# A change to a kernel

A Trainium2 kernel in raw Bass. Each change is traced through the code before it is run; then its result is given, and at the end why.

## The inputs

The reference program's inputs, by name, type and shape:

~~~text
L0_attn_a_x: float32 [4, 512, 128]
L0_attn_a_q_w: float32 [16, 64, 128]
L0_attn_a_q_b: float32 [16, 1, 64]
L0_attn_a_k_w: float32 [16, 64, 128]
L0_attn_a_k_b: float32 [16, 1, 64]
L0_attn_a_v_w: float32 [16, 64, 128]
L0_attn_a_v_b: float32 [16, 1, 64]
L0_attn_a_l_w: float32 [128, 1024]
L0_attn_a_l_b: float32 [1, 128]
L0_attn_b_w_attn: float32 [384, 128]
L0_attn_b_w_proj: float32 [128, 128]
L0_ffn_Wr: float32 [128, 16]
L0_ffn_Wg: float32 [16, 128, 64]
L0_ffn_Wu: float32 [16, 128, 64]
L0_ffn_Wd: float32 [16, 64, 128]
L0_ffn_Sg: float32 [128, 128]
L0_ffn_Su: float32 [128, 128]
L0_ffn_Sd: float32 [128, 128]
L1_attn_a_slope_rate: float32 [8, 1, 1]
L1_attn_a_qkvu_w: float32 [512, 128]
L1_attn_a_qkvu_b: float32 [512]
L1_attn_a_out_w: float32 [128, 128]
L1_attn_a_out_b: float32 [128]
L1_attn_a_theta: float32 [8, 1, 16]
L1_attn_b_w_norm_in: float32 [128]
L1_attn_b_w_norm_out: float32 [128]
L1_attn_b_router_w1: float32 [128, 64]
L1_attn_b_router_w2: float32 [64, 3]
L1_attn_b_router_b2: float32 [3]
L1_attn_b_ttt_w1: float32 [128, 32]
L1_attn_b_ttt_b1: float32 [32]
L1_attn_b_ttt_w2: float32 [32, 32]
L1_attn_b_ttt_b2: float32 [32]
L1_attn_b_lambdas: float32 [8]
L1_attn_b_slr_wq1: float32 [128, 32]
L1_attn_b_slr_wq2: float32 [128, 32]
L1_attn_b_slr_wk1: float32 [128, 32]
L1_attn_b_slr_wk2: float32 [128, 32]
L1_attn_b_slr_wv: float32 [128, 32]
L1_attn_b_slr_wo: float32 [32, 128]
L1_attn_b_slr_lam: float32 []
L1_attn_b_landmarks: float32 [64, 128]
L1_attn_b_mix_w: float32 [256, 128]
L1_attn_b_bus_compress: float32 [128, 128]
L1_attn_b_bus_expand: float32 [128, 128]
L1_attn_b_bus_publish: float32 [128, 128]
L1_ffn_W1: float32 [512, 128]
L1_ffn_b1: float32 [512]
L1_ffn_W2: float32 [128, 512]
L1_ffn_b2: float32 [128]
L2_attn_a_Wq: float32 [128, 128]
L2_attn_a_bq: float32 [128]
L2_attn_a_Wk: float32 [128, 128]
L2_attn_a_bk: float32 [128]
L2_attn_a_Wv: float32 [128, 128]
L2_attn_a_bv: float32 [128]
L2_attn_a_Wo: float32 [128, 128]
L2_attn_a_bo: float32 [128]
L2_attn_a_beta: float32 [1]
L2_attn_b_in_proj_w: float32 [512, 128]
L2_attn_b_conv_w: float32 [256, 4]
L2_attn_b_conv_b: float32 [256]
L2_attn_b_x_proj_w: float32 [96, 256]
L2_attn_b_dt_proj_w: float32 [256, 64]
L2_attn_b_dt_proj_b: float32 [256]
L2_attn_b_A_log: float32 [256, 16]
L2_attn_b_D: float32 [256]
L2_attn_b_out_proj_w: float32 [128, 256]
L2_ffn_gate_w: float32 [8, 128]
L2_ffn_gate_b: float32 [8]
L2_ffn_w1: float32 [8, 128, 176]
L2_ffn_b1: float32 [8, 176]
L2_ffn_w3: float32 [8, 128, 176]
L2_ffn_b3: float32 [8, 176]
L2_ffn_w2: float32 [8, 176, 128]
L2_ffn_b2: float32 [8, 128]
L2_ffn_sw1: float32 [128, 176]
L2_ffn_sb1: float32 [176]
L2_ffn_sw3: float32 [128, 176]
L2_ffn_sb3: float32 [176]
L2_ffn_sw2: float32 [176, 128]
L2_ffn_sb2: float32 [128]
L3_attn_a_qkv_w: float32 [128, 384]
L3_attn_a_qkv_b: float32 [384]
L3_attn_a_out_w: float32 [128, 128]
L3_attn_a_out_b: float32 [128]
L3_attn_b_in_proj_w: float32 [128, 512]
L3_attn_b_conv_w: float32 [256, 1, 4]
L3_attn_b_conv_b: float32 [256]
L3_attn_b_x_proj_w: float32 [256, 96]
L3_attn_b_dt_proj_w: float32 [64, 256]
L3_attn_b_dt_proj_b: float32 [256]
L3_attn_b_A_log: float32 [256, 16]
L3_attn_b_D_param: float32 [256]
L3_attn_b_out_proj_w: float32 [256, 128]
L3_ffn_wf: float32 [128, 128]
L3_ffn_uf: float32 [128, 128]
L3_ffn_bf: float32 [128]
L3_ffn_wi: float32 [128, 128]
L3_ffn_ui: float32 [128, 128]
L3_ffn_bi: float32 [128]
L3_ffn_wc: float32 [128, 128]
L3_ffn_uc: float32 [128, 128]
L3_ffn_bc: float32 [128]
L3_ffn_wo: float32 [128, 128]
L3_ffn_uo: float32 [128, 128]
L3_ffn_bo: float32 [128]
L3_ffn_in_c: float32 [128]
~~~

## The kernel

This version passes the check below. Parts that the changes do not touch are left out, as marked.

~~~python
from contextlib import ExitStack
import numpy as np
import concourse.bass as bass
from concourse import mybir
F32 = mybir.dt.float32
BF16 = mybir.dt.bfloat16
ALU = mybir.AluOpType
ACT = mybir.ActivationFunctionType
AX = mybir.AxisListType
B, S, D = 4, 512, 128
P = 128
TT = S // P
# ... lines 13 to 17 left out
        self.sem, self.per = sem, per
    def at(self, b, k):
        return b * self.per + k
# ... lines 21 to 52 left out
    def w(self, group, name, lo=0, hi=None):
        at, rows, width = self.columns[group][name]
        hi = width if hi is None else hi
        return self.weights[group][0:rows, at + lo:at + hi]
    def all_rows(self, group, name):
        at, _, width = self.columns[group][name]
# ... lines 59 to 63 left out
def normalise(nc, core, name):
    L = Layer(nc, name, core, [],
              centred=B,
              square=B,
              kept=B,
              var=B,
              eps=B,
              rstd=B,
# ... lines 72 to 74 left out
    with L.ctx:
        centred, square = L.sb("centred", [P, B, S]), L.sb("square", [P, B, S])
        small = L.sb("small", [P, 2, B, TT])
        diag = L.sb("diag", [P, B, TT, P])
# ... lines 79 to 90 left out
                        pe.wait_ge(L["square"].sem, L["square"].at(0, b + 1))
# ... lines 92 to 94 left out
                        mm.then_inc(L["var"].sem, 1)
                    b = step - 3
                    if b >= 0:
                        pe.wait_ge(L["diag"].sem, L["diag"].at(0, b + 1))
                        pe.wait_ge(L["kept"].sem, L["kept"].at(0, b + 1))
                        pe.matmul(banks[:, b, :], core.w("const", "ones"), diag[:, b, :, :], start=True, stop=True)\
                            .then_inc(L["spread"].sem, 1)
# ... lines 102 to 105 left out
                    act.activation(square[:, b, :], banks[:, b, :], ACT.Square).then_inc(L["square"].sem, 1)
# ... lines 107 to 111 left out
                        dve.wait_ge(L["square"].sem, L["square"].at(0, b + 1))
# ... lines 113 to 115 left out
                        dve.wait_ge(L["var"].sem, L["var"].at(0, b + 1))
                        dve.tensor_scalar(small[:, 0, b, :], ps_var[:, b, 0:TT], LN_EPS, None, ALU.add)\
                            .then_inc(L["eps"].sem, 1)
                    b = step - 2
                    if 0 <= b < B:
                        dve.wait_ge(L["rstd"].sem, L["rstd"].at(0, b + 1))
                        dve.tensor_tensor(diag[:, b, :, :], eye.unsqueeze(1).to_broadcast([P, TT, P]),
                                          small[:, 1, b, :].unsqueeze(2).to_broadcast([P, TT, P]), ALU.mult)\
                            .then_inc(L["diag"].sem, 1)
# ... lines 125 to 127 left out
                        dve.wait_ge(L["spread"].sem, L["spread"].at(0, b + 1))
# ... lines 129 to 133 left out
                    pool.wait_ge(L["eps"].sem, L["eps"].at(0, b + 1))
                    pool.tensor_tensor(small[:, 1, b, :], small[:, 0, b, :], core.w("const", "minus_half", 0, TT), ALU.pow)\
                        .then_inc(L["rstd"].sem, 1)
    L.close()
class NextNorm:
# ... lines 139 to 142 left out
        self.L, self.banks, self.steps, self.last = L, banks, steps, last
# ... lines 144 to 160 left out
    def centre(self, pe, b):
        L, n = self.L, b - self.first
        if not self.last:
            pe.wait_ge(L["done"].sem, L["done"].at(0, self.steps * (b + 1)))
        pe.wait_ge(self.xn.sem, self.xn.at(0, self.free(b)))
        pe.matmul(self.bank(b), L.core.w("const", "centre"), L.core.x[:, b * S:(b + 1) * S], start=True, stop=True,
                  skip_group_check=True).then_inc(self.centred.sem, 1)
    def square(self, act, b):
        n = b - self.first
        act.wait_ge(self.centred.sem, self.centred.at(0, n + 1))
        act.wait_ge(self.var_in.sem, self.var_in.at(0, n))
        act.activation(self.square_sb[:, :], self.bank(b), ACT.Square).then_inc(self.squared.sem, 1)
    def keep(self, dve, b):
        n = b - self.first
        dve.wait_ge(self.squared.sem, self.squared.at(0, n + 1))
        dve.wait_ge(self.xn.sem, self.xn.at(0, self.free(b)))
        dve.tensor_copy(self.kept[:, (b - self.first) % len(self.banks), :], self.bank(b)).then_inc(self.copied.sem, 1)
    def var(self, pe, b):
        n = b - self.first
        pe.wait_ge(self.squared.sem, self.squared.at(0, n + 1))
        pe.wait_ge(self.copied.sem, self.copied.at(0, n + 1))
        for t in range(TT):
            mm = pe.matmul(self.bank(b)[:, t:t + 1], self.square_sb[:, t * P:(t + 1) * P],
                           self.L.core.w("const", "mean", 0, 1), start=True, stop=True, skip_group_check=True)
        mm.then_inc(self.var_in.sem, 1)
    def eps(self, dve, b):
        n = b - self.first
        dve.wait_ge(self.var_in.sem, self.var_in.at(0, n + 1))
        dve.wait_ge(self.powered.sem, self.powered.at(0, n))
        dve.tensor_scalar(self.small[:, 0, :], self.bank(b)[:, 0:TT], LN_EPS, None, ALU.add).then_inc(self.eps_in.sem, 1)
    def rstd(self, pool, b):
        n = b - self.first
        pool.wait_ge(self.eps_in.sem, self.eps_in.at(0, n + 1))
        pool.wait_ge(self.diag_in.sem, self.diag_in.at(0, n))
        pool.tensor_tensor(self.small[:, 1, :], self.small[:, 0, :], self.L.core.w("const", "minus_half", 0, TT), ALU.pow)\
            .then_inc(self.powered.sem, 1)
    def diag(self, dve, b):
        n = b - self.first
        dve.wait_ge(self.powered.sem, self.powered.at(0, n + 1))
        dve.wait_ge(self.spread_in.sem, self.spread_in.at(0, n))
        dve.tensor_tensor(self.diag_sb[:, :, :], self.L.core.w("const", "eye").unsqueeze(1).to_broadcast([P, TT, P]),
                          self.small[:, 1, :].unsqueeze(2).to_broadcast([P, TT, P]), ALU.mult)\
            .then_inc(self.diag_in.sem, 1)
    def spread(self, pe, b):
        n = b - self.first
        pe.wait_ge(self.diag_in.sem, self.diag_in.at(0, n + 1))
        pe.wait_ge(self.eps_in.sem, self.eps_in.at(0, n + 1))
        pe.matmul(self.bank(b), self.L.core.w("const", "ones"), self.diag_sb[:, :, :], start=True, stop=True,
                  skip_group_check=True).then_inc(self.spread_in.sem, 1)
    def scale(self, dve, b):
        n = b - self.first
        dve.wait_ge(self.copied.sem, self.copied.at(0, n + 1))
        dve.wait_ge(self.spread_in.sem, self.spread_in.at(0, n + 1))
        dve.tensor_tensor(self.L.core.xn[:, b * S:(b + 1) * S], self.kept[:, (b - self.first) % len(self.banks), :], self.bank(b), ALU.mult)\
            .then_inc(self.xn.sem, 1)
HEADS, HD = 16, 64
def query_softmax_attention(nc, core, name, inner):
# ... lines 218 to 221 left out
    L = Layer(nc, name, core, ["mha"], **NextNorm.SIGNALS,
              v_ps=2 * TT * B, v_sb=2 * TT * B, qk_ps=2 * GROUPS, qk_sb=2 * GROUPS,
              scores=STEPS, top=STEPS, shift=STEPS, probs=2 * STEPS, inverse=STEPS, vs=STEPS,
              ctx_ps=STEPS, ctx_sb=GROUPS, joined=GROUPS, done=GROUPS)
    with L.ctx:
        w = lambda n, lo, hi: core.w("mha", n, lo, hi)
        scale = float(HD) ** -0.5
# ... lines 229 to 235 left out
        ps_ctx, misc, last = L.ps("ps_ctx", [P, S]), L.ps("misc", [P, 2, S]), L.ps("last", [P, S])
        nx = NextNorm(L, last[:, :], steps=PAIRS)
# ... lines 238 to 460 left out
    L = Layer(nc, name, core, [group], **NextNorm.SIGNALS, **NextNorm.LAST,
              logits=1, route=23, expd=1, turned=1, parts_in=1, weights=B, weights_in=B,
              up=N, first=N, product=N, silu=N, spread=B * routed, hidden=B * routed, down=N, added=B, cast=4, done=B)
# ... lines 464 to 481 left out
        nx = NextNorm(L, aux[:, :])
        late = NextNorm(L, out[:, 0, :], last=True)
# ... lines 484 to 498 left out
                pe.wait_ge(L["in_xn"].sem, L["in_xn"].at(0, 1))
# ... lines 500 to 508 left out
                pe.wait_ge(L["in_xn"].sem, L["in_xn"].at(0, 1))
# ... lines 510 to 525 left out
        def spread(pe, n):
            b, m = tile_of(n)
            pe.wait_ge(L["parts_in"].sem, L["parts_in"].at(0, 1))
            pe.wait_ge(L["hidden"].sem, L["hidden"].at(0, routed_before(n)))
            pe.matmul(psc[:, :], pick16[:, m * P:(m + 1) * P], part_rows[:, b * S:(b + 1) * S], start=True, stop=True)\
                .then_inc(L["spread"].sem, 1)
# ... lines 532 to 585 left out
            dve.wait_ge(L["spread"].sem, L["spread"].at(0, routed_before(n) + 1))
# ... lines 587 to 778 left out
KJ, KG = 4, 4
KEPT, RECENT = 391, 64
DROPPED = S - KEPT
# ... lines 782 to 790 left out
def keep_attention(nc, core, name, inner, last_in):
# ... lines 792 to 794 left out
    L = Layer(nc, name, core, ["keep", "bitffn"], **NextNorm.SIGNALS, **NextNorm.LAST, eye16=1, later16=1, blank=3, rowsum=2, total=1, gamma=2, scaled=2, rounded=2, clipped=2, ones_first=1, ones_rows=2 * B - 1, v_one=1,
              front=2 * B, high=2 * B, rest=2 * B, mid=2 * B, low=2 * B, loaded=16 * 24 * B,
              s1=B * SPB, top1=B * SPB, exp1=B * KJ * 16, fold1=B * KJ, sum1=B * KJ * 2, total1=B * KJ * 2, inv1=B * KJ * TT, hits=B * KJ * TT,
              choice=2 * ROUNDS + 13, masked0=64, masked1=64, masked2=64, masked3=64,
              s2=SLOTS, top2=SLOTS, lower=4 * B * KT, rows=B * KT, q2=B * KT,
              st=2 * SLOTS, exp2=2 * SLOTS, av=PAIRS, c_sb=B * KJ, c_turn=B * KJ, c_inv=B * KJ, c_out=B * KJ,
              pv=B, v=B, o_turn=B, o_sb=B, projected=B, done=B)
    with L.ctx:
        w = lambda n, *a: core.w("keep", n, *a)
        scale = float(KHD) ** -0.5
# ... lines 805 to 809 left out
        shared = L.sb("shared", [P, 3 * KG * S])
# ... lines 811 to 827 left out
        nx = NextNorm(L, ring[:, 0, :], buffers=(rest[:, 0:1, :], rest[:, 1, :], fold[:, :, :]))
        late = NextNorm(L, ring[:, 5, :], last=True, buffers=(outs_t[:, :].unsqueeze(1), c_sb[:, :], fold[:, :, :]))
        probs1, at = {}, 0
# ... lines 831 to 855 left out
                pe.wait_ge(L["in_xn"].sem, L["in_xn"].at(0, 1))
            pe.matmul(aux[:, :], w(("wq", "wk")[i]), core.xn[:, b * S:(b + 1) * S], start=True, stop=True)\
                .then_inc(L["front"].sem, 1)
        def high_part(act, b, i):
            n = 2 * b + i
            act.wait_ge(L["front"].sem, L["front"].at(0, n + 1))
# ... lines 862 to 923 left out
                pe.wait_ge(L["in_xn"].sem, L["in_xn"].at(0, 1))
# ... lines 925 to 1002 left out
        def choose(dve):
# ... lines 1004 to 1015 left out
            last = best[:, (DROPPED - 1) % 8:(DROPPED - 1) % 8 + 1]
# ... lines 1017 to 1169 left out
                pe.wait_ge(L["in_xn"].sem, L["in_xn"].at(0, 1))
# ... lines 1171 to 1376 left out
LH, LHD = 8, 16
FG = 2
HG = LH // FG
LROWS = 32
def linear_attention(nc, core, name, inner, last_in):
    L = Layer(nc, name, core, ["light"], **NextNorm.SIGNALS, **NextNorm.LAST, masks=LH, growth=1, blank=2, angle=16, table=FG,
# ... lines 1383 to 1385 left out
              var=B, eps=B, rstd=B, diag=B, spread=B, scaled=B, projected=B, done=B)
    with L.ctx:
# ... lines 1388 to 1398 left out
        state = L.sb("state", [P, 2, FG, TT, HG * LHD])
        energy = L.sb("energy", [P, LH, S])
        square, gated = L.sb("square", [P, S]), L.sb("gated", [P, S])
        sums, diag = L.sb("sums", [P, 2, TT]), L.sb("diag", [P, TT, P])
        front = L.ps("front", [P, 2, S])
        heads = L.ps("heads", [P, HG, S])
        mix, last = L.ps("mix", [P, S]), L.ps("last", [P, S])
        nx, late = NextNorm(L, last[:, :]), NextNorm(L, last[:, :], last=True)
# ... lines 1407 to 1418 left out
                pe.wait_ge(L["in_xn"].sem, L["in_xn"].at(0, 1))
# ... lines 1420 to 1424 left out
                    pe.wait_ge(L["state"].sem, L["state"].at(0, b))
# ... lines 1426 to 1468 left out
            pe.wait_ge(L["state"].sem, L["state"].at(0, b + 1))
# ... lines 1470 to 1484 left out
            pe.wait_ge(L["square"].sem, L["square"].at(0, b + 1))
# ... lines 1486 to 1489 left out
            mm.then_inc(L["var"].sem, 1)
        def spread_rstd(pe, b):
            pe.wait_ge(L["diag"].sem, L["diag"].at(0, b + 1))
            pe.wait_ge(L["eps"].sem, L["eps"].at(0, b + 1))
            pe.matmul(mix[:, :], core.w("const", "ones"), diag[:, :, :], start=True, stop=True, skip_group_check=True)\
                .then_inc(L["spread"].sem, 1)
# ... lines 1496 to 1499 left out
                pe.wait_ge(L["in_xn"].sem, L["in_xn"].at(0, 1))
# ... lines 1501 to 1522 left out
            act.wait_ge(L["var"].sem, L["var"].at(0, b))
            act.activation(square[:, :], mix[:, :], ACT.Square).then_inc(L["square"].sem, 1)
# ... lines 1525 to 1571 left out
                .then_inc(L["state"].sem, 1)
        def gate(dve, b):
            dve.wait_ge(L["square"].sem, L["square"].at(0, b + 1))
# ... lines 1575 to 1578 left out
            dve.wait_ge(L["var"].sem, L["var"].at(0, b + 1))
            dve.wait_ge(L["rstd"].sem, L["rstd"].at(0, b))
            dve.tensor_scalar(sums[:, 0, :], mix[:, 0:TT], 1e-6, None, ALU.add).then_inc(L["eps"].sem, 1)
        def make_diag(dve, b):
            dve.wait_ge(L["rstd"].sem, L["rstd"].at(0, b + 1))
            dve.wait_ge(L["spread"].sem, L["spread"].at(0, b))
            dve.tensor_tensor(diag[:, :, :], eye.unsqueeze(1).to_broadcast([P, TT, P]),
                              sums[:, 1, :].unsqueeze(2).to_broadcast([P, TT, P]), ALU.mult).then_inc(L["diag"].sem, 1)
        def scale_gated(dve, b):
            dve.wait_ge(L["spread"].sem, L["spread"].at(0, b + 1))
# ... lines 1589 to 1841 left out
def landmark_layer(nc, core, name, inner, last_in):
# ... lines 1843 to 1851 left out
    with L.ctx:
# ... lines 1853 to 1877 left out
        drive = (joined, mix)
# ... lines 1879 to 2407 left out
def pair_attention(nc, core, name, inner, last_in):
# ... lines 2409 to 2411 left out
    with L.ctx:
# ... lines 2413 to 2428 left out
        def project(pe, b):
            if b == 0:
                pe.wait_ge(L["prep"].sem, L["prep"].at(0, 4))
            if b == B - 1 and last_in:
                pe.wait_ge(L["in_xn"].sem, L["in_xn"].at(0, 1))
# ... lines 2434 to 2449 left out
        def project_out(pe, b):
            if b == 0 and last_in:
                pe.wait_ge(L["in_xn"].sem, L["in_xn"].at(0, 1))
# ... lines 2453 to 2509 left out
        with nc.Block() as block:
# ... lines 2511 to 2534 left out
            def _(act):
                act.activation(col[:, 0, 2:3], w("beta"), ACT.Exp).then_inc(L["expb"].sem, 1)
# ... lines 2537 to 2600 left out
def cell(nc, core, name, last_in):
    L = Layer(nc, name, core, ["cell"], **NextNorm.LAST, start=1, gates=3 * B, opened=3 * B, kept=B, new=B, state=B,
              first=B, answer=B, answered=B, done=B)
    with L.ctx:
# ... lines 2605 to 2612 left out
        def from_input(pe, b):
            if b >= 2:
                pe.wait_ge(L["opened"].sem, L["opened"].at(0, 3 * (b - 1)))
            if b == B - 1 and last_in:
                pe.wait_ge(L["in_xn"].sem, L["in_xn"].at(0, 1))
            for j, m in enumerate(("wf", "wi", "wc")):
                pe.matmul(ps[:, b % 2, j, :], w(m), xn(b), start=True, stop=False)
        def from_state(pe, b):
            pe.wait_ge(L["start"].sem, L["start"].at(0, 1))
            pe.wait_ge(L["state"].sem, L["state"].at(0, b))
            for j, m in enumerate(("uf", "ui", "uc")):
                pe.matmul(ps[:, b % 2, j, :], w(m), c[:, :], start=False, stop=True).then_inc(L["gates"].sem, 1)
        def answer_input(pe, b):
            if last_in:
                pe.wait_ge(L["in_xn"].sem, L["in_xn"].at(0, 1))
            pe.wait_ge(L["answered"].sem, L["answered"].at(0, max(b - 1, 0)))
            pe.matmul(out[:, b % 2, :], w("wo"), xn(b), start=True, stop=False).then_inc(L["first"].sem, 1)
        def answer_state(pe, b):
            pe.wait_ge(L["state"].sem, L["state"].at(0, B))
            pe.matmul(out[:, b % 2, :], w("uo"), c[:, :], start=False, stop=True).then_inc(L["answer"].sem, 1)
        with nc.Block() as block:
# ... lines 2634 to 2657 left out
            def _(act):
# ... lines 2659 to 2669 left out
                for b in range(B):
                    act.wait_ge(L["answer"].sem, L["answer"].at(0, b + 1))
                    act.wait_ge(L["done"].sem, L["done"].at(0, max(b - 1, 0)))
                    if b == 0:
                        act.wait_ge(L["state"].sem, L["state"].at(0, B))
# ... lines 2675 to 2677 left out
            def _(dve):
                dve.tensor_copy(c[:, :], w("in_c").to_broadcast([P, S])).then_inc(L["start"].sem, 1)
# ... lines 2680 to 2682 left out
                for b in range(B):
                    dve.wait_ge(L["opened"].sem, L["opened"].at(0, 3 * b + 1))
                    dve.wait_ge(L["start"].sem, L["start"].at(0, 1))
                    dve.wait_ge(L["state"].sem, L["state"].at(0, b))
# ... lines 2687 to 2691 left out
                    dve.tensor_tensor(c[:, :], ig[:, :], h[:, 0, :], ALU.add).then_inc(L["state"].sem, 1)
# ... lines 2693 to 2700 left out
            def _(pool):
                if last_in:
                    late.rstd(pool, B - 1)
    L.close()
DI, NS, CONV, RANK = 256, 16, 4, 64
CT = DI // P
def state_space(nc, core, name, g, inner, last_in):
    PAIRS = B * NS
    RING = 3
    L = Layer(nc, name, core, [g], **NextNorm.SIGNALS, **NextNorm.LAST, consts=1, a_exp=1, a_neg=1, taps=CT,
              skip_diag=CT,
              xps=CT, xraw=1, u=CT, zps=CT, zraw=CT, zs=CT,
# ... lines 2713 to 2719 stand in the diff
        w = lambda n, *at: core.w(g, n, *at)
        w_taps = L.sb("w_taps", [P, CONV, DI])
        skip_diag = L.sb("skip_diag", [P, CT, P])
        zs, delta = (L.sb(n, [P, 2, CT, S]) for n in ("zs", "delta"))
        u, du = (L.sb(n, [P, CT, S]) for n in ("u", "du"))
# ... lines 2725 to 2729 left out
        spread16 = L.sb("spread16", [3 * R, NS, P], BF16)
        scratch = nc.dram_tensor(f"{name}_rows", (B, NS * S), F32, kind="Internal").ap()
        a = L.sb("a", [P, CT, NS])
        bsb = L.sb("bsb", [P, RING, 2, S])
        drive = L.sb("drive", [P, RING, CT, S])
        state, read = (L.sb(n, [P, 2, CT, S]) for n in ("state", "read"))
        y = L.sb("y", [P, CT, S])
        positive = L.sb("positive", [P, CT, S])
        decay, py = L.ps("decay", [P, 2, CT, S]), L.ps("py", [P, CT, S])
        pc, front = (L.ps(n, [P, S]) for n in ("pc", "front"))
        kept, square = L.sb("kept", [P, 1, S]), L.sb("square", [P, S])
        nx = NextNorm(L, front[:, :], buffers=(kept, square, square[:, :].rearrange("p (t q) -> p t q", q=P)))
        late = NextNorm(L, front[:, :], last=True, shared=nx)
        eye = core.w("const", "eye")
        def x_bank(b, t):
            return decay[:, 0, 0, :] if b == 0 and t == 1 else front[:, :]
        def pre_bank(b, t):
            return decay[:, 0, 0, :] if b == 0 and t == 0 else front[:, :]
        def z_bank(b, t):
            return front[:, :] if b else decay[:, 1, t, :]
        def project_z(pe, b, t):
            if b and t == 0:
                pe.wait_ge(L["soft_abs"].sem, L["soft_abs"].at(b, CT))
                pe.wait_ge(L["soft_pos"].sem, L["soft_pos"].at(b, CT))
            if b == 1 and t == 0 and last_in:
                pe.wait_ge(L["in_xn"].sem, L["in_xn"].at(0, 1))
# ... lines 2756 to 2762 stand in the diff
                .then_inc(L["zps"].sem, 1)
        def project_x(pe, b, t, taps):
            if taps[0] == 0 and b == 1 and t == 0:
# ... lines 2766 to 2772 stand in the diff
                pe.wait_ge(L["in_xn"].sem, L["in_xn"].at(0, 1))
            ps = x_bank(b, t)
            for back in taps:
# ... lines 2776 to 2780 left out
        def project_low(pe, b):
            pe.wait_ge(L["u"].sem, L["u"].at(b, CT))
            for t in range(CT):
                mm = pe.matmul(front[:, :], w("w_x", t * P, (t + 1) * P), u[:, t, :],
                               start=t == 0, stop=t == CT - 1)
            mm.then_inc(L["low"].sem, 1)
        def project_delta(pe, b, t):
            pe.wait_ge(L["low_sb"].sem, L["low_sb"].at(b, 1))
            if b and t:
                pe.wait_ge(L["soft_abs"].sem, L["soft_abs"].at(b, t))
                pe.wait_ge(L["soft_pos"].sem, L["soft_pos"].at(b, t))
            pe.matmul(pre_bank(b, t), core.all_rows(g, "w_dt")[P - RANK:, t * P:(t + 1) * P], low[P - RANK:, :],
                      start=True, stop=True).then_inc(L["pre"].sem, 1)
        def project_out(pe, b):
            pe.wait_ge(L["gated"].sem, L["gated"].at(b, CT))
            if b + 2 < B:
                pe.wait_ge(L["soft_abs"].sem, L["soft_abs"].at(b + 2, CT))
                pe.wait_ge(L["soft_pos"].sem, L["soft_pos"].at(b + 2, CT))
# ... lines 2799 to 2805 left out
        def spread_c(pe, k):
            b, n = divmod(k, NS)
            if n == 0:
                pe.wait_ge(L["split"].sem, L["split"].at(b, 5))
            if k:
                pe.wait_ge(L["read"].sem, L["read"].at(0, k))
            pe.matmul(pc[:, :], spread16[:, n, :], parts[:, b % 2, :], start=True, stop=True)\
                .then_inc(L["rows_c"].sem, 1)
        def add_skip(pe, b, t):
            if b:
                pe.wait_ge(L["gated"].sem, L["gated"].at(b - 1, t + 1))
            else:
                pe.wait_ge(L["skip_diag"].sem, L["skip_diag"].at(0, t + 1))
            pe.matmul(py[:, t, :], skip_diag[:, t, :], u[:, t, :], start=True, stop=False, skip_group_check=True)
        def add_up(pe, k):
            pe.wait_ge(L["read"].sem, L["read"].at(0, k + 1))
            for t in range(CT):
                mm = pe.matmul(py[:, t, :], eye, read[:, k % 2, t, :], start=False, stop=k % NS == NS - 1,
                               skip_group_check=True)
            mm.then_inc(L["summed"].sem, 1)
        def between(pe, b, n):
            if b + 1 < B:
                if n < 4:
# ... lines 2829 to 2852 stand in the diff
                if n == 5:
                    nx.spread(pe, 0)
                if n == 7:
                    project_out(pe, b - 1)
                if n == 8:
                    pe.wait_ge(L["done"].sem, L["done"].at(b - 1, 1))
                    nx.centre(pe, 1)
                if n == 9:
                    nx.var(pe, 1)
                if n == 11:
                    nx.spread(pe, 1)
                if n == 12:
                    nx.centre(pe, 2)
                if n == 13:
                    nx.var(pe, 2)
                if n == 15:
                    nx.spread(pe, 2)
        def raw_z(act, b, t):
            act.wait_ge(L["zps"].sem, L["zps"].at(b, t + 1))
            if b >= 2:
                act.wait_ge(L["gated"].sem, L["gated"].at(b - 2, t + 1))
            act.activation(zs[:, b % 2, t, :], front[:, :], ACT.Copy).then_inc(L["zraw"].sem, 1)
        def raw_x(act, b):
            act.wait_ge(L["xps"].sem, L["xps"].at(b, 1))
            act.wait_ge(L["du"].sem, L["du"].at(b - 1, CT))
# ... lines 2878 to 2889 stand in the diff
                act.wait_ge(L["du"].sem, L["du"].at(b - 1, CT))
                act.wait_ge(L["summed"].sem, L["summed"].at(b - 1, 1))
            if b and t == 0:
                act.wait_ge(L["xraw"].sem, L["xraw"].at(b - 1, 1))
                act.activation(u[:, 0, :], u[:, 0, :], ACT.Silu).then_inc(L["u"].sem, 1)
            else:
                act.activation(u[:, t, :], x_bank(b, t), ACT.Silu, bias=w("conv_b", t, t + 1)).then_inc(L["u"].sem, 1)
        def magnitude(act, b, t):
            act.wait_ge(L["pre"].sem, L["pre"].at(b, t + 1))
            if b >= 2:
                act.wait_ge(L["decay"].sem, L["decay"].at(b - 1, 0))
            act.activation(delta[:, b % 2, t, :], pre_bank(b, t), ACT.Abs, bias=w("dt_b", t, t + 1))\
                .then_inc(L["soft_abs"].sem, 1)
        def positive_part(act, b, t):
            act.wait_ge(L["pre"].sem, L["pre"].at(b, t + 1))
            if b:
                act.wait_ge(L["delta"].sem, L["delta"].at(b - 1, t + 1))
            act.activation(positive[:, t, :], pre_bank(b, t), ACT.Relu, bias=w("dt_b", t, t + 1))\
                .then_inc(L["soft_pos"].sem, 1)
        def soft_exp(act, b, t):
            act.wait_ge(L["soft_abs"].sem, L["soft_abs"].at(b, t + 1))
# ... lines 2911 to 2923 left out
        def decays(act, k, t):
            b, n = divmod(k, NS)
            if n == 0:
                act.wait_ge(L["delta"].sem, L["delta"].at(b, t + 1))
            if k >= 2:
                act.wait_ge(L["state"].sem, L["state"].at(0, k - 1))
            act.activation(decay[:, k % 2, t, 1:], delta[:, b % 2, t, 1:], ACT.Exp, scale=a[:, t, n:n + 1])\
                .then_inc(L["decay"].sem, 1)
# ... lines 2932 to 2946 left out
        def add_positive(dve, b, t):
            dve.wait_ge(L["soft_log"].sem, L["soft_log"].at(b, t + 1))
            dve.wait_ge(L["soft_pos"].sem, L["soft_pos"].at(b, t + 1))
            dve.tensor_tensor(delta[:, b % 2, t, :], delta[:, b % 2, t, :], positive[:, t, :], ALU.add)\
# ... lines 2951 to 2957 stand in the diff
                                   decay[:, k % 2, :, :].rearrange("p t s -> p (t s)"),
                                   drive[:, k % RING, :, :].rearrange("p t s -> p (t s)"), 0.0,
                                   ALU.mult, ALU.add).then_inc(L["state"].sem, 1)
        def read_out(dve, k):
            dve.wait_ge(L["state"].sem, L["state"].at(0, k + 1))
            dve.wait_ge(L["rows_c"].sem, L["rows_c"].at(0, k + 1))
            if k >= 2:
                dve.wait_ge(L["summed"].sem, L["summed"].at(0, k - 1))
            dve.tensor_tensor(read[:, k % 2, :, :], state[:, k % 2, :, :],
                              pc[:, :].unsqueeze(1).to_broadcast([P, CT, S]), ALU.mult).then_inc(L["read"].sem, 1)
        def gate(dve, b):
            for t in range(CT):
                dve.wait_ge(L["summed"].sem, L["summed"].at(b, NS))
                dve.wait_ge(L["zs"].sem, L["zs"].at(b, t + 1))
                if b:
                    dve.wait_ge(L["projected"].sem, L["projected"].at(b - 1, 1))
                dve.tensor_tensor(y[:, t, :], py[:, t, :], zs[:, b % 2, t, :], ALU.mult).then_inc(L["gated"].sem, 1)
        def finish(dve, b):
            dve.wait_ge(L["projected"].sem, L["projected"].at(b, 1))
            dve.tensor_tensor(core.batch(b), front[:, :], core.batch(b), ALU.add).then_inc(L["done"].sem, 1)
        with nc.Block() as block:
            @block.tensor
            def _(pe):
# ... lines 2981 to 2989 stand in the diff
                spread_c(pe, 0)
                for t in range(CT):
# ... lines 2992 to 3004 stand in the diff
                    nx.var(pe, B - 1)
                    nx.spread(pe, B - 1)
            @block.scalar
# ... lines 3008 to 3022 stand in the diff
                act.wait_ge(L["zeroed"].sem, L["zeroed"].at(0, 1))
                for k in range(PAIRS):
                    b, n = divmod(k, NS)
                    ahead = b + 1 < B
                    decays(act, k, 0)
                    decays(act, k, 1)
# ... lines 3029 to 3053 stand in the diff
                        nx.square(act, (n - 4) // 5)
                if inner == B:
                    nx.square(act, B - 1)
            @block.vector
            def _(dve):
                for t in range(CT):
                    dve.tensor_tensor(w_taps[:, :, t * P:(t + 1) * P],
                                      w("w_in", t * P, (t + 1) * P).unsqueeze(1).to_broadcast([P, CONV, P]),
                                      w("conv_rows").rearrange("p (i c) -> p i c", i=CONV)[:, :, t * P:(t + 1) * P], ALU.mult)\
                        .then_inc(L["taps"].sem, 1)
                for t in range(CT):
                    dve.tensor_scalar(skip_diag[:, t, :], eye, w("skip", t, t + 1), None, ALU.mult)\
                        .then_inc(L["skip_diag"].sem, 1)
                split_parts(dve, 0)
                for t in range(CT):
# ... lines 3069 to 3075 stand in the diff
                dve.tensor_scalar(a[:, :, :], a[:, :, :], -1.0, None, ALU.mult).then_inc(L["a_neg"].sem, 1)
                for t in range(CT):
# ... lines 3078 to 3107 stand in the diff
                        if n == 5:
                            nx.eps(dve, 0)
                        if n == 6:
# ... lines 3111 to 3115 left out
                        if n == 10:
                            nx.keep(dve, 1)
                        if n == 11:
                            nx.eps(dve, 1)
# ... lines 3120 to 3125 left out
                        if n == 15:
                            nx.eps(dve, 2)
# ... lines 3128 to 3132 left out
                if inner == B:
                    nx.keep(dve, B - 1)
                    nx.eps(dve, B - 1)
# ... lines 3136 to 3138 left out
            def _(sync):
                for b in range(B):
                    sync.wait_ge(L["low_sb"].sem, L["low_sb"].at(b, 1))
                    sync.dma_start(scratch[b].rearrange("(n s) -> n s", s=S), low[0:NS, :]).then_inc(L["rows_out"].sem, 16)
                    sync.wait_ge(L["rows_out"].sem, L["rows_out"].at(b, 16))
# ... lines 3144 to 3150 stand in the diff
            @block.gpsimd
            def _(pool):
                pool.tensor_copy(spread16[:, :, :], core.w("const", "spread")[:, NS:].unsqueeze(2)
# ... lines 3154 to 3164 stand in the diff
                    pool.wait_ge(L[f"bsb{k // 2 % RING}"].sem, L[f"bsb{k // 2 % RING}"].at(k // 2 // RING, 16))
                    if k >= RING:
                        pool.wait_ge(L["state"].sem, L["state"].at(0, k - RING + 1))
# ... lines 3168 to 3174 stand in the diff
                nx.rstd(pool, 2)
                if inner == B:
                    nx.rstd(pool, B - 1)
    L.close()
# ... lines 3179 to 3181 left out
VARIANTS = 4
def elu_attention(nc, core, name, inner, last_in):
    L = Layer(nc, name, core, ["elu"], **NextNorm.SIGNALS, **NextNorm.LAST, blank=3,
              pq=B, pk=B, relu=2 * B, expo=2 * B, feats=2 * B, variant=B, pv=B, v=B, kturn=B, ktok=B,
              states=B, state=(TT - 1) * B, energy=VARIANTS * B, masked=4 * VARIANTS * B, mixed=VARIANTS * B,
              c_sb=VARIANTS * B, c_turn=VARIANTS * B, norm=2 * VARIANTS * B, outs=VARIANTS * B,
              turned=B, outs_sb=B, projected=B, done=B)
    with L.ctx:
# ... lines 3190 to 3195 left out
        state = L.sb("state", [P, 2, TT - 1, VARIANTS, P])
# ... lines 3197 to 3202 left out
        pmix, last = L.ps("mix", [P, S]), L.ps("last", [P, S])
# ... lines 3204 to 3209 left out
        def project_q(pe, b):
            if b == B - 1 and last_in:
                pe.wait_ge(L["in_xn"].sem, L["in_xn"].at(0, 1))
            if b:
                pe.wait_ge(L["state"].sem, L["state"].at(0, (TT - 1) * b))
# ... lines 3215 to 3251 left out
        def mix(pe, b, j):
            n = VARIANTS * b + j
            if j == 0:
                pe.wait_ge(L["state"].sem, L["state"].at(0, (TT - 1) * (b + 1)))
# ... lines 3256 to 3288 left out
        def project_out(pe, b):
            pe.wait_ge(L["outs_sb"].sem, L["outs_sb"].at(0, b + 1))
            pe.wait_ge(L["nx_xn"].sem, L["nx_xn"].at(0, b))
            if b == 0 and last_in:
                pe.wait_ge(L["in_xn"].sem, L["in_xn"].at(0, 1))
            pe.matmul(last[:, :], w("wo"), outs_t[:, :], start=True, stop=True, skip_group_check=True)\
                .then_inc(L["projected"].sem, 1)
        def expand(act, b, i):
# ... lines 3297 to 3302 left out
            act.activation(expo[:, i, :], front[:, i, :], ACT.Exp, bias=w(bias)).then_inc(L["expo"].sem, 1)
# ... lines 3304 to 3334 left out
        def take_states(dve, b):
            by_head = lambda m: m.rearrange("p (r j e) -> p r j e", r=4, j=VARIANTS)
            for t in range(1, TT):
# ... lines 3338 to 3341 left out
                dve.tensor_tensor(state[:, b % 2, t - 1, :, :].rearrange("p j (r w) -> p r j w", r=4)[:, :, :, 0:EW],
                                  by_head(front[:, 0, at:at + EH * EW]), by_head(core.w("const", "block16")),
                                  ALU.mult).then_inc(L["state"].sem, 1)
# ... lines 3345 to 3746 left out
~~~

## The check

Each version is built for the chip and then run in the instruction-level simulator with its race detector on. The run must end, and the outputs must be finite and agree with the reference within bounds. A version can fail by a data race, a semaphore race, a deadlock, NaN or inf, wrong values, a read of memory that it has not written, or a refusal by the build. The simulator fills memory that was never written with NaN and refuses most reads of bytes that still belong to an earlier tile.

## Change 1, to the kernel above

~~~diff
--- before.py
+++ after.py
@@ -2713,7 +2713,7 @@
               low=1, low_sb=1, split=5,
               pre=CT, soft_abs=CT, soft_exp=CT, soft_log=CT, soft_pos=CT, delta=CT, du=CT,
               rows_out=16, bsb0=16, bsb1=16, bsb2=16, rows_c=NS, zeroed=1,
-              decay=2 * NS, drive=NS, state=NS, read=NS, summed=NS,
+              decay=2 * NS, drive=NS, drive_first=1, state=NS, read=NS, summed=NS,
               gated=CT, projected=1, done=1)
     with L.ctx:
         R = 2 * NS
@@ -2756,7 +2756,7 @@
             if b >= 2 and t == 0:
                 pe.wait_ge(L["done"].sem, L["done"].at(b - 2, 1))
             if b and t:
-                pe.wait_ge(L["zraw"].sem, L["zraw"].at(b - 1, t))
+                pe.wait_ge(L["zraw"].sem, L["zraw"].at(b, t))
             if b == B - 1 and last_in:
                 pe.wait_ge(L["in_xn"].sem, L["in_xn"].at(0, 1))
             pe.matmul(z_bank(b, t), w("w_in", DI + t * P, DI + (t + 1) * P), core.normed(b), start=True, stop=True)\
@@ -2766,7 +2766,7 @@
                 pe.wait_ge(L["soft_abs"].sem, L["soft_abs"].at(0, CT))
                 pe.wait_ge(L["soft_pos"].sem, L["soft_pos"].at(0, CT))
             if taps[0] == 0 and b >= 2 and t == 0:
-                pe.wait_ge(L["zraw"].sem, L["zraw"].at(b - 2, CT))
+                pe.wait_ge(L["zraw"].sem, L["zraw"].at(b - 1, CT))
             if taps[0] == 0 and b and t:
                 pe.wait_ge(L["xraw"].sem, L["xraw"].at(b - 1, 1))
             if b == B - 1 and last_in:
@@ -2829,24 +2829,24 @@
                     project_x(pe, b + 1, n // 2, (0, 1) if n % 2 == 0 else (2, 3))
                 if n == 6:
                     project_low(pe, b + 1)
-                if n in (7, 9):
-                    project_delta(pe, b + 1, (n - 7) // 2)
+                if n in (7, 8):
+                    project_delta(pe, b + 1, n - 7)
                 if n == 11 and b:
                     project_out(pe, b - 1)
                 if b == 0 and last_in:
-                    if n == 10:
+                    if n == 11:
                         pe.wait_ge(L["soft_abs"].sem, L["soft_abs"].at(1, CT))
                         pe.wait_ge(L["soft_pos"].sem, L["soft_pos"].at(1, CT))
                         late.centre(pe, B - 1)
-                    if n == 11:
+                    if n == 14:
                         late.var(pe, B - 1)
-                    if n == 13:
+                    if n == 15:
                         late.spread(pe, B - 1)
                 if n in (14, 15):
                     project_z(pe, b + 1, n - 14)
             else:
                 if n == 2:
-                    pe.wait_ge(L["zraw"].sem, L["zraw"].at(b - 1, CT))
+                    pe.wait_ge(L["zraw"].sem, L["zraw"].at(b, CT))
                     nx.centre(pe, 0)
                 if n == 3:
                     nx.var(pe, 0)
@@ -2878,12 +2878,8 @@
             act.wait_ge(L["summed"].sem, L["summed"].at(b - 1, 1))
             act.activation(u[:, 0, :], front[:, :], ACT.Identity, bias=w("conv_b", 0, 1)).then_inc(L["xraw"].sem, 1)
         def silu_z(act, b, t):
-            if b:
-                act.wait_ge(L["zraw"].sem, L["zraw"].at(b - 1, t + 1))
-                act.activation(zs[:, b % 2, t, :], zs[:, b % 2, t, :], ACT.Silu).then_inc(L["zs"].sem, 1)
-            else:
-                act.wait_ge(L["zps"].sem, L["zps"].at(0, t + 1))
-                act.activation(zs[:, 0, t, :], z_bank(0, t), ACT.Silu).then_inc(L["zs"].sem, 1)
+            act.wait_ge(L["zraw"].sem, L["zraw"].at(b, t + 1))
+            act.activation(zs[:, b % 2, t, :], zs[:, b % 2, t, :], ACT.Silu).then_inc(L["zs"].sem, 1)
         def silu_x(act, b, t):
             act.wait_ge(L["xps"].sem, L["xps"].at(b, t + 1))
             if b:
@@ -2951,7 +2947,10 @@
                 .then_inc(L["delta"].sem, 1)
         def scan(dve, k):
             dve.wait_ge(L["decay"].sem, L["decay"].at(0, CT * (k + 1)))
-            dve.wait_ge(L["drive"].sem, L["drive"].at(0, k + 1))
+            if k:
+                dve.wait_ge(L["drive"].sem, L["drive"].at(0, k))
+            else:
+                dve.wait_ge(L["drive_first"].sem, L["drive_first"].at(0, 1))
             if k >= 2:
                 dve.wait_ge(L["read"].sem, L["read"].at(0, k - 1))
             dve.tensor_tensor_scan(state[:, k % 2, :, :].rearrange("p t s -> p (t s)"),
@@ -2981,9 +2980,9 @@
                 for t in range(CT):
                     pe.wait_ge(L["taps"].sem, L["taps"].at(0, t + 1))
                     project_x(pe, 0, t, (0, 1, 2, 3))
+                project_low(pe, 0)
                 for t in range(CT):
                     project_z(pe, 0, t)
-                project_low(pe, 0)
                 for t in range(CT):
                     project_delta(pe, 0, t)
                 pe.wait_ge(L["consts"].sem, L["consts"].at(0, 1))
@@ -2992,13 +2991,13 @@
                     add_skip(pe, 0, t)
                 for k in range(PAIRS):
                     b, n = divmod(k, NS)
+                    between(pe, b, n)
                     if k + 1 < PAIRS:
                         spread_c(pe, k + 1)
                     if b and n == 0:
                         for t in range(CT):
                             add_skip(pe, b, t)
                     add_up(pe, k)
-                    between(pe, b, n)
                 project_out(pe, B - 1)
                 if inner == B:
                     nx.centre(pe, B - 1)
@@ -3008,15 +3007,13 @@
             def _(act):
                 for t in range(CT):
                     silu_x(act, 0, t)
-                for t in range(CT):
-                    silu_z(act, 0, t)
                 copy_low(act, 0)
+                act.activation(a[:, :, :], w("a_log").rearrange("p (t n) -> p t n", t=CT), ACT.Exp)\
+                    .then_inc(L["a_exp"].sem, 1)
                 for t in range(CT):
                     magnitude(act, 0, t)
                 for t in range(CT):
                     soft_exp(act, 0, t)
-                act.activation(a[:, :, :], w("a_log").rearrange("p (t n) -> p t n", t=CT), ACT.Exp)\
-                    .then_inc(L["a_exp"].sem, 1)
                 for t in range(CT):
                     soft_log(act, 0, t)
                 act.wait_ge(L["a_neg"].sem, L["a_neg"].at(0, 1))
@@ -3029,25 +3026,25 @@
                     if n in (1, 2) and b:
                         raw_z(act, b, n - 1)
                     if ahead:
-                        if n == 3:
+                        if n == 4:
                             raw_x(act, b + 1)
                         if n == 6:
                             for t in range(CT):
                                 silu_x(act, b + 1, t)
-                        if n == 8:
+                        if n == 9:
                             copy_low(act, b + 1)
-                        if n in (9, 11):
-                            magnitude(act, b + 1, (n - 9) // 2)
-                            positive_part(act, b + 1, (n - 9) // 2)
-                        if n == 11:
+                        if n in (10, 11):
+                            magnitude(act, b + 1, n - 10)
+                            positive_part(act, b + 1, n - 10)
+                        if n == 12:
                             for t in range(CT):
                                 soft_exp(act, b + 1, t)
-                        if n == 12:
+                        if n == 13:
                             for t in range(CT):
                                 soft_log(act, b + 1, t)
-                        if n == 13 and b == 0 and last_in:
+                        if n == 14 and b == 0 and last_in:
                             late.square(act, B - 1)
-                    if n == 6 and b:
+                    if n == 6:
                         for t in range(CT):
                             silu_z(act, b, t)
                     if not ahead and n in (4, 10, 14):
@@ -3069,7 +3066,10 @@
                     dve.wait_ge(L["soft_abs"].sem, L["soft_abs"].at(0, t + 1))
                     dve.tensor_scalar(positive[:, t, :], pre_bank(0, t), w("dt_b", t, t + 1), 0.0, ALU.add, ALU.max)\
                         .then_inc(L["soft_pos"].sem, 1)
-                dve.wait_ge(L["zs"].sem, L["zs"].at(0, CT))
+                for t in range(CT):
+                    dve.wait_ge(L["zps"].sem, L["zps"].at(0, t + 1))
+                    dve.tensor_copy(zs[:, 0, t, :], z_bank(0, t)).then_inc(L["zraw"].sem, 1)
+                dve.wait_ge(L["zraw"].sem, L["zraw"].at(0, CT))
                 dve.wait_ge(L["soft_pos"].sem, L["soft_pos"].at(0, CT))
                 dve.memset(decay[:, :, :, 0:1], 0.0).then_inc(L["zeroed"].sem, 1)
                 dve.wait_ge(L["a_exp"].sem, L["a_exp"].at(0, 1))
@@ -3078,30 +3078,36 @@
                     add_positive(dve, 0, t)
                 dve.wait_ge(L["delta"].sem, L["delta"].at(0, CT))
                 dve.wait_ge(L["u"].sem, L["u"].at(0, CT))
-                dve.tensor_tensor(du[:, 1, :], delta[:, 0, 1, :], u[:, 1, :], ALU.mult).then_inc(L["du"].sem, 1)
+                for t in range(CT):
+                    dve.tensor_tensor(du[:, t, :], delta[:, 0, t, :], u[:, t, :], ALU.mult).then_inc(L["du"].sem, 1)
+                dve.wait_ge(L["du"].sem, L["du"].at(0, CT))
+                dve.wait_ge(L["bsb0"].sem, L["bsb0"].at(0, 16))
+                dve.tensor_tensor(drive[:, 0, :, :], du[:, :, :], bsb[:, 0, 0, :].unsqueeze(1).to_broadcast([P, CT, S]),
+                                  ALU.mult).then_inc(L["drive_first"].sem, 1)
                 for k in range(PAIRS):
                     b, n = divmod(k, NS)
                     scan(dve, k)
                     if k:
                         read_out(dve, k - 1)
+                    if b == 1 and n == 0 and last_in:
+                        late.scale(dve, B - 1)
                     if b and n == 1:
                         gate(dve, b - 1)
                     if b + 1 < B:
-                        if n == 8:
+                        if n == 9:
                             split_parts(dve, b + 1)
-                        if n in (12, 13):
-                            add_positive(dve, b + 1, n - 12)
-                        if b and n == 13:
+                        if n == 13:
+                            for t in range(CT):
+                                add_positive(dve, b + 1, t)
+                        if b and n == 14:
                             finish(dve, b - 1)
                         if b == 0 and last_in:
-                            if n == 12:
+                            if n == 13:
                                 late.keep(dve, B - 1)
-                            if n == 13:
+                            if n == 14:
                                 late.eps(dve, B - 1)
-                            if n == 14:
+                            if n == 15:
                                 late.diag(dve, B - 1)
-                            if n == 15:
-                                late.scale(dve, B - 1)
                     else:
                         if n == 4:
                             nx.keep(dve, 0)
@@ -3144,7 +3150,8 @@
                     for h in range(NS // 2):
                         j = b * NS // 2 + h
                         if j >= RING:
-                            sync.wait_ge(L["drive"].sem, L["drive"].at(0, 2 * (j - RING + 1)))
+                            sync.wait_ge(L["drive"].sem, L["drive"].at(0, 2 * (j - RING + 1) - 1))
+                            sync.wait_ge(L["drive_first"].sem, L["drive_first"].at(0, 1))
                         sync.dma_start(bsb[:, j % RING, :, :].rearrange("p i s -> p (i s)"),
                                        scratch[b, 2 * h * S:2 * (h + 1) * S].unsqueeze(0).to_broadcast([P, 2 * S]))\
                             .then_inc(L[f"bsb{j % RING}"].sem, 16)
@@ -3154,11 +3161,14 @@
                                  .to_broadcast([3 * R, NS, P])).then_inc(L["consts"].sem, 1)
                 for k in range(PAIRS):
                     b, n = divmod(k, NS)
+                    if k == 0:
+                        pool.wait_ge(L["du"].sem, L["du"].at(0, CT))
+                        continue
                     if n == 0:
-                        for t in range(CT if b else 1):
+                        for t in range(CT):
                             pool.wait_ge(L["delta"].sem, L["delta"].at(b, t + 1))
                             pool.wait_ge(L["u"].sem, L["u"].at(b, t + 1))
-                            pool.wait_ge(L["drive"].sem, L["drive"].at(b, 0))
+                            pool.wait_ge(L["drive"].sem, L["drive"].at(b, -1))
                             pool.tensor_tensor(du[:, t, :], delta[:, b % 2, t, :], u[:, t, :], ALU.mult)\
                                 .then_inc(L["du"].sem, 1)
                         pool.wait_ge(L["du"].sem, L["du"].at(b, CT))
@@ -3168,7 +3178,7 @@
                     pool.tensor_tensor(drive[:, k % RING, :, :], du[:, :, :],
                                        bsb[:, k // 2 % RING, k % 2, :].unsqueeze(1).to_broadcast([P, CT, S]), ALU.mult)\
                         .then_inc(L["drive"].sem, 1)
-                    if k == 15 and last_in:
+                    if k == 17 and last_in:
                         late.rstd(pool, B - 1)
                     if b == B - 1 and n in (6, 12):
                         nx.rstd(pool, n // 6 - 1)
~~~

### Trace

1. Inventory, in diff order.
- Signals: `drive_first=1` added.
- `project_z` t=1 wait: `zraw` index b-1 becomes b. `project_x` wait: b-2 becomes b-1.
- `between`: delta projections at n 7, 8. Late norm at n 11 (centre), 14 (var), 15 (spread), formerly 10, 11, 13. `nx.centre(0)` waits `zraw.at(b, CT)`.
- `silu_z`: always in place from `zs`.
- `scan`: waits `drive` k, or `drive_first` at k=0.
- PE prologue: `project_low(0)` precedes `project_z(0)`. PE loop: `between` precedes `spread_c` and `add_up`.
- ACT prologue: `silu_z` gone, `a_exp` earlier. ACT loop: `raw_x`, `copy_low`, `magnitude`, the soft steps and `late.square` move; `silu_z` also runs at b=0.
- DVE prologue: copies z banks to `zs`, makes both `du` halves and drive 0. DVE loop: split, add, finish and late steps move; `late.scale` goes to b=1, n=0.
- Sync: ring wait one lower, plus `drive_first`.
- Pool: k=0 skipped; `drive.at(b, -1)`; `late.rstd` at k=17.

2. Drive counts. Pool increments for k=1..63, so after pair k the count is k. `scan` at k=1 waits 1, at k=31 waits 31, at k=63 waits 63, each naming its own drive. Pool's `drive.at(1, -1)` is 15, covering k=1..15; drive 0 is covered by Pool's earlier `state` waits at k>=3, since scan 0 waited on `drive_first`. Both readers of `du` are finished before it is rewritten.

3. Ring `bsb`. For j=3, slot 0 held k=0 and 1. Sync waits `drive` >= 2*(1)-1 = 1 and `drive_first` >= 1. For j=31, it waits 2*29-1 = 57, and slot 1 held k=56, 57. The DVE wait for `bsb0` at 16 sits before its `drive_first` increment, so the second increment series on `bsb0` cannot meet it. Drive slot 0 is rewritten by Pool at k=3 after `state` >= 1.

4. z signals. `zraw` now counts b=0: DVE gives 1, 2; `raw_z(1, 0)` gives 3. `project_z(1, 1)` waits `zraw.at(1, 1)` = 3, the same evacuation as before. It comes at n=15, and ACT issues `raw_z(1, 0)` at k=17 behind `decays(17)`, needing state 16, which is scan 15. Scan 15 needs read 14, no later PE product. That wait can be met. The b=0 in-place Silu waits `zraw.at(0, t+1)`, satisfied by the DVE copies.

5. Prologue banks. `project_low(0)` waits `u` = 2, so `front` and `decay[:, 0, 0, :]` have been read. The z outputs go to `decay[:, 1, t, :]`; DVE waits `zps`, copies PSUM to SBUF, then waits `zraw` = 2 before the memset of column 0. ACT waits `zeroed` before `decays`. The new DVE operands are one PSUM input, or two SBUF inputs in a multiply, all starting at partition 0.

6. Does moving `between` ahead of `spread_c` starve an earlier step? At n=7, `project_delta(1, 0)` waits `low_sb`, copied by ACT at k=9 behind `decays(9)`, needing state 8 (scan 7). Scan 7 needs read 6; `read_out(5)` needs `rows_c` 6. All were issued. At n=8, `soft_abs` comes at ACT k=10, needing state 9: scan 8 wants read 7, which wants `rows_c` 7, already issued. At n=11, `soft_abs.at(1, CT)` comes at ACT k=11, needing state 10; scan 9 wants read 8 and `rows_c` 8, issued at PE k=7. No cycle here.

7. Late norm through n=14 when `last_in` holds. PE `late.centre` is at n=11. ACT `late.square` at k=14 needs state 13 first. DVE `late.keep` at k=13 waits `squared`; scans 12 and 13 precede it, so ACT reaches the square. PE `late.var` at n=14 then issues.

8. What follows `late.var` in the same call `between(pe, 0, 14)`? The unchanged lines are `if n in (14, 15):` and `project_z(pe, b + 1, n - 14)`, giving `project_z(pe, 1, 0)`. Inside stands
`if b == 1 and t == 0 and last_in:`
`pe.wait_ge(L["in_xn"].sem, L["in_xn"].at(0, 1))`.
Value 1 on `in_xn` is the last norm's completion: `scale` ends with `.then_inc(self.xn.sem, 1)`. The constructor that binds the name is left out, but `**NextNorm.LAST` together with the `last_in` waits in every layer identifies it.

9. Who produces that increment? Only `late.scale(dve, B - 1)`, now in the DVE loop at b=1, n=0. It waits `spread_in` >= 1. That comes from `late.spread`, now issued in `between(pe, 0, 15)`, later on the same PE queue. PE's matmuls start in program order, and a wait in PE's instruction stream holds what follows. So PE at k=14 waits for DVE k=16, which waits for PE k=15.

10. Is there any way round? Formerly `late.spread` was at n=13 and `late.scale` at DVE n=15, so the wait at n=14 had its spread already issued. DVE meanwhile can run `late.eps` at k=14, since `late.var` is ahead of the blocked wait. At k=15, scan 15 and `read_out(14)` proceed with `rows_c` 15 (issued at PE k=13) and `summed` 13. Then `late.diag` waits `powered`; Pool at k=17 needs state 15 and can supply it. At k=16, scan 16 wants read 15 and can go, but `read_out(15)` wants `rows_c` 16, which is `spread_c(15)`, behind PE's blocked wait. DVE therefore stops even before `late.scale`. The cycle is closed twice over.

11. The late step itself: Pool's k=17 comes after `late.eps` at k=14, so `late.rstd` is no added cycle. Some last-batch `nx` placements on DVE are left out and settle nothing here.

12. Weighing. Drive renumbering, ring reuse, the z path and the prologue hold. The certain fault is PE's `in_xn` wait in `project_z(1, 0)` at pair 14, placed ahead of the `late.spread` that it needs. It occurs on every schedule where this layer is built with `last_in`; the calls are not printed, but the change reworks that branch. No earlier wrong access is met. The forecast is a deadlock.

Verdict before the run: it deadlocks (chance of passing: 5 in 100).

### Result

The version deadlocked.

~~~text
DeadlockException: Deadlock detected!
simulate(): machine quiescent with 28 timeline(s) still parked — deadlock:
  core 0 I-16335: parked on SemWait { wait: SyncWait { sync_type: semaphore, id: 141, ant_name: Some("l10_in_xn"), wait_mode: sem_ge_imm, wait_value: Some(1), wait_reg: None }, receive_overhead_ns: 29 }
  core 0 I-16855: parked on SemWait { wait: SyncWait { sync_type: semaphore, id: 176, ant_name: Some("l10_zps"), wait_mode: sem_ge_imm, wait_value: Some(3), wait_reg: None }, receive_overhead_ns: 8 }
[cut]
~~~

## Trying a fix

Steps 8 to 10 found it: `l10_in_xn` at 1 is the wait in `project_z(1, 0)`, and `l10_zps` at 3 is ACT's `raw_z(1, 0)`. The repair must issue `late.spread` first, so the z projections follow it at n=15.

~~~diff
--- before.py
+++ after.py
@@ -2843,6 +2843,7 @@
                     if n == 15:
                         late.spread(pe, B - 1)
-                if n in (14, 15):
-                    project_z(pe, b + 1, n - 14)
+                if n == 15:
+                    for t in range(CT):
+                        project_z(pe, b + 1, t)
             else:
                 if n == 2:
~~~

PE now issues `spread_c(15)` and `late.spread` before it waits for `in_xn`, so `read_out(15)` and `late.scale` can run. `project_z(1, 1)` then needs only ACT's pair 17, after scan 15. Counts and the protection of `front` stay. The main risk is hidden: `nx.spread(pe, 2)` now precedes the last `add_up`, and DVE's tail is left out; a `gate` before `nx.diag` there would deadlock. Chance of passing: 80 in 100.

The patched version passed the check.

The run confirms the cure: `late.spread` now precedes the wait in program order. The patched version was not run on a chip. Given up is the place of `project_z(pe, b + 1, 0)` at n=14, also for batches 2 and 3 and without `last_in`, where the fault did not ask for it. The forecast's risk rested on DVE's left-out tail; the pass shows no deadlock there.

## Why change 1 failed

A wait may stand in an in-order instruction stream only behind every step of that stream which its producer needs, directly or through other engines. The rule comes from the code and the message. Before the change, `late.spread` at PE n=13 and `late.scale` at DVE n=15 kept it for the wait at n=14. The Trainium skill's page on debugging hangs lists unsatisfiable semaphore waits as a cause, so a chip would hang too (not run).

The trace in hindsight. The forecast was right. Steps 8 to 10 decided it. Step 4's account of `raw_z(1, 0)` at k=17 fits the second parked line. Step 6 is false in one place: "`rows_c` 8, issued at PE k=7"; `spread_c(pe, k + 1)` issues `spread_c(7)` at k=6. Its conclusion stands. Step 8 overstates in "the `last_in` waits in every layer": `normalise` and `query_softmax_attention` have no `last_in` parameter. Step 8 inferred the binding of `in_xn` from a left-out constructor, and step 12 assumed a layer built with `last_in`; the parked `l10_in_xn` wait settles the latter and supports the former. The patched version passed once the z projection followed `late.spread`, which bears the cycle out.

To carry over. When steps of a cross-engine chain are moved in unrolled loops, check each wait against the new position of every step on its own queue that its producer needs, directly or through other engines, and repeat this when a call holding a wait moves ahead of other steps of its queue.
